# A change to a kernel

A Trainium2 kernel in raw Bass. Each change is traced through the code before it is run; then its result is given, and at the end why.

## The inputs

From the reference program:

~~~python
kernel_name = 'mk_cond_seq_d2_seqx_r2_dd6e07'
~~~

The reference program's inputs, by name, type and shape:

~~~text
x: float32 [8, 1024, 512]
cond_2048: float32 [8, 1024]
mask_BxS_ff1: float32 [8, 1024]
L0_cond_norm_w: float32 [512]
L0_cond_norm_b: float32 [512]
L0_cond_q_w: float32 [512, 512]
L0_cond_q_b: float32 [512]
L0_cond_k_w: float32 [512, 512]
L0_cond_k_b: float32 [512]
L0_cond_v_w: float32 [512, 512]
L0_cond_v_b: float32 [512]
L0_cond_emb_w: float32 [1024, 1024]
L0_cond_emb_b: float32 [1024]
L0_cond_sb_norm_w: float32 [512]
L0_cond_sb_norm_b: float32 [512]
L0_cond_out_w: float32 [512, 512]
L0_cond_out_b: float32 [512]
L1_cond_ln_g: float32 [512]
L1_cond_ln_b: float32 [512]
L1_cond_ada_w: float32 [1536, 1024]
L1_cond_ada_b: float32 [1536]
L1_cond_in_proj_w: float32 [2048, 512]
L1_cond_conv_w: float32 [1024, 4]
L1_cond_conv_b: float32 [1024]
L1_cond_x_proj_w: float32 [96, 1024]
L1_cond_dt_proj_w: float32 [1024, 64]
L1_cond_dt_proj_b: float32 [1024]
L1_cond_A_log: float32 [1024, 16]
L1_cond_D_param: float32 [1024]
L1_cond_out_proj_w: float32 [512, 1024]
~~~

## The kernel

This version passes the check below. Parts that the changes do not touch are left out, as marked.

~~~python
import numpy as np
from contextlib import ExitStack
import concourse.bass as bass
from concourse import mybir
from concourse.alu_op_type import AluOpType as ALU
F32 = mybir.dt.float32
F32R = mybir.dt.float32r
ACT = mybir.ActivationFunctionType
P = 128
B, T, D = 8, 1024, 512
H, HD = 16, 32
TE = 1024
DI, NS, DTR, DC = 1024, 16, 64, 4
XD = DTR + 2 * NS
NT = T // P
KD = D // P
KE = TE // P
ND = DI // P
HG = P // HD
G = D // P
TB = T // 512
DG = 2
DL = ND // DG
EPS = 1e-5
BIG = 1e6
TILES = HG * NT
HALF = NT // 2
LAG = 6
PRO = 10
COLS = {}
_at = 0
for _name, _n in (("nw", KD), ("nb", KD), ("qb", KD), ("kb", KD), ("sw", KD), ("sb", KD), ("lg", KD), ("lb", KD),
                  ("cw", ND * DC), ("cb", ND), ("dtb", ND), ("alog", ND * NS), ("mask", B * NT)):
    COLS[_name] = (_at, _n)
    _at += _n
NPAR = _at
class Signal:
    def __init__(self, sem, per, first=0):
        self.sem, self.per, self.first = sem, per, first
    def reach(self, eng, b, n, alone=False):
        eng.wait_ge(self.sem, b * self.per + (n + self.first))
        if alone:
            eng.nop(nofuse=True)
def build(nc, x, condT, mask, params, q_w, k_w, v_w, v_b, emb_w, emb_b, out_w, out_b,
          adaT, ada_b, inT, xpT, dtT, D_row, opT, out):
    ctx = ExitStack()
    with ctx:
        def sb(name, shape):
            return ctx.enter_context(nc.sbuf_tensor(name, shape, F32))
        def sig(name, per, first=0):
            return Signal(ctx.enter_context(nc.semaphore(name)), per, first)
        b_rows = nc.dram_tensor("b_rows", (NS, T), F32).ap()
        gate_rows = nc.dram_tensor("gate_rows", (B, D), F32).ap()
        x1_keep = nc.dram_tensor("x1_keep", (P, NT * D), F32).ap()
        area_xT = sb("area_xT", [P, KD, T])
        area_w1 = sb("area_w1", [P, KD * T])
        area_w2 = sb("area_w2", [P, KD * T])
        area_u = sb("area_u", [P, ND * T])
        area_dt = sb("area_dt", [P, DL * T])
        area_h = sb("area_h", [P, 2 * DL * T])
        area_s = sb("area_s", [P, 4 * T])
        area_acc = sb("area_acc", [P, NT * DI])
        xdT = sb("xdT", [P, T])
        xT = area_xT
        X = area_u[:, 0:NT * D].rearrange("p (n d) -> p n d", n=NT)
        Y = area_u[:, NT * D:2 * NT * D].rearrange("p (n d) -> p n d", n=NT)
# ... lines 67 to 69 left out
        V = area_acc[:, 4 * T:5 * T].rearrange("p (m c) -> p m c", m=NT)
        mask_add = area_acc[:, 5 * T:6 * T]
        yT = area_acc[:, 6 * T:6 * T + 2 * P].rearrange("p (r c) -> p r c", r=2)
        q_stack = ctx.enter_context(nc.sbuf_tensor("q_stack", [P, 2, T], F32R))
        k_stack = ctx.enter_context(nc.sbuf_tensor("k_stack", [P, 2, T], F32R))
        PT = area_h[:, :].rearrange("p (r m c) -> p r m c", r=2, m=NT)
        S = area_s[:, 0:3 * T].rearrange("p (r t) -> p r t", r=3)
        wq = area_s[:, 3 * T:3 * T + KD * P].rearrange("p (k c) -> p k c", k=KD)
        wk = area_s[:, 3 * T + KD * P:4 * T].rearrange("p (k c) -> p k c", k=KD)
        wv = area_w1[:, 0:KD * D].rearrange("p (k c) -> p k c", k=KD)
        wo = area_w1[:, KD * D:2 * KD * D].rearrange("p (k c) -> p k c", k=KD)
        wx = area_w2[:, :].rearrange("p (k c) -> p k c", k=KD)
        wz = area_w1[:, :].rearrange("p (k c) -> p k c", k=KD)
        wp = area_w2[:, :].rearrange("p (k c) -> p k c", k=ND)
        U = area_u[:, :].rearrange("p (n t) -> p n t", n=ND)
        dT = area_dt[:, :].rearrange("p (n t) -> p n t", n=DL)
        hs = area_h[:, :].rearrange("p (r n t) -> p r n t", r=2, n=DL)
        dbu = area_s[:, 0:2 * T].rearrange("p (r t) -> p r t", r=2)
        bb = area_s[:, 2 * T:4 * T].rearrange("p (r t) -> p r t", r=2)
        acc = area_acc[:, :].rearrange("p (n d) -> p n d", n=NT)
        XW = T + 8
# ... lines 91 to 100 left out
        def col(name, i, n=1):
            at = COLS[name][0]
            return par[:, at + i:at + i + n]
        ident = sb("ident", [P, P])
        vb_bc = area_w2[:, 0:D]
        ob_bc = area_w2[:, D:2 * D]
        gate_bc = sb("gate_bc", [P, D])
# ... lines 108 to 117 left out
        negmax = sb("negmax", [P, TILES])
        den = sb("den", [P, TILES])
# ... lines 120 to 131 left out
        ps = ctx.enter_context(nc.psum_tensor("ps", [P, 8, 512], F32))
        def banks(i, n=TB):
            return ps[:, i:i + n, :].rearrange("p a c -> p (a c)")
        s_par = sig("params_loaded", 0)
# ... lines 136 to 144 left out
        s_gate = sig("gate_stored", 0)
        s_x = sig("x_loaded", 16)
        s_mask = sig("mask_loaded", 16)
        s_wvo = sig("wv_wo_biases_loaded", 64)
# ... lines 149 to 154 left out
        s_gbc = sig("gate_broadcast", 16)
# ... lines 156 to 161 left out
            def __init__(self, n):
                self.stats = sig(f"{n}_stats", NT)
                self.mv = sig(f"{n}_mean_var", NT)
                self.small = sig(f"{n}_small_steps", 3)
                self.rstd = sig(f"{n}_rstd", 1)
                self.xhat = sig(f"{n}_xhat", NT)
                self.tp = sig(f"{n}_transposed", 2 * KD)
                self.ready = sig(f"{n}_ready", 2 * KD)
# ... lines 170 to 177 left out
        s_sc = sig("scores_ready", G * TILES, NT + 1)
        s_mx = sig("masked_and_max", G * TILES)
        s_ex = sig("exp_ready", G * TILES)
        s_pt = sig("probs_transposed", G * TILES * 2)
        s_pa = sig("probsT_copied_act", G * TILES)
        s_pv = sig("probsT_copied_dve", G * TILES)
        s_av = sig("av_ready", G * HG * 2)
        s_yc = sig("yT_copied", G * HG * 2)
        s_yt = sig("y_transposed", G * HG * 2)
        s_rd = sig("den_reciprocal", G * HG * 2)
        s_yn = sig("y_normalised", G * HG * 2)
# ... lines 189 to 208 left out
        UN = ND * NS
        s_dbu = sig("dbu_ready", UN, DL + 1)
# ... lines 211 to 214 left out
        s_zp = sig("z_projected", NT, 1)
        s_sz = sig("silu_z_ready", NT)
        s_yg = sig("gated", NT, 1)
        s_ygt = sig("gated_transposed", NT)
        s_yge = sig("gatedT_ready", NT)
        s_o = sig("ssm_out_projected", NT, 1)
        s_og = sig("out_gated", NT, 1)
# ... lines 222 to 224 left out
        def _(sp):
# ... lines 226 to 229 left out
            sp.dma_start(condc, condT.rearrange("(k p) b -> p k b", p=P)).then_inc(s_par.sem, 16)
            sp.dma_start(ebias[:, 0:2 * D], emb_b.partition_broadcast(B)).then_inc(s_par.sem, 16)
            sp.dma_start(ebias[:, 2 * D:5 * D], ada_b.partition_broadcast(B)).then_inc(s_par.sem, 16)
            sp.dma_start(wdt[0:DTR, :], dtT).then_inc(s_par.sem, 16)
            for k in range(KE):
                sp.dma_start(emb_st[:, k, :], emb_w[k * P:(k + 1) * P, :]).then_inc(s_emb.sem, 16)
                sp.dma_start(ada_st[k], adaT[k * P:(k + 1) * P, :]).then_inc(s_emb.sem, 16)
            sp.wait_ge(s_erb.sem, 1)
            sp.dma_start(gate_rows, erow[:, 4 * D:5 * D]).then_inc(s_gate.sem, 16)
            sp.wait_ge(s_gate.sem, 16)
            sp.wait_ge(s_pro.sem, PRO)
            with sp.Fori(0, B) as b:
                s_dbu.reach(sp, b, 0)
                sp.dma_start(X, x[bass.ds(b, 1), :, :].rearrange("a (n p) d -> p (a n) d", p=P)).then_inc(s_x.sem, 16)
                s_yg.reach(sp, b, 0)
                sp.dma_start(mask_add, mask[bass.ds(b, 1), :].rearrange("a t -> (a t)").partition_broadcast(P)
                             ).then_inc(s_mask.sem, 16)
                s_zp.reach(sp, b, 0)
                sp.dma_start(wv, v_w.rearrange("(k p) c -> p k c", p=P)).then_inc(s_wvo.sem, 16)
                sp.dma_start(wo, out_w.rearrange("(k p) c -> p k c", p=P)).then_inc(s_wvo.sem, 16)
                s_o.reach(sp, b, 0)
                sp.dma_start(vb_bc, v_b.partition_broadcast(P)).then_inc(s_wvo.sem, 16)
                sp.dma_start(ob_bc, out_b.partition_broadcast(P)).then_inc(s_wvo.sem, 16)
                s_og.reach(sp, b, 0)
                sp.dma_start(gate_bc[:, :], gate_rows[bass.ds(b, 1), :].rearrange("a t -> (a t)").partition_broadcast(P)
                             ).then_inc(s_gbc.sem, 16)
                with sp.Fori(0, G) as g:
                    s_qk.reach(sp, b, g * 2)
                    sp.dma_start(wq, q_w[:, bass.ds(g * P, P)].rearrange("(k p) c -> p k c", p=P)).then_inc(s_wqk.sem, 16)
                    sp.dma_start(wk, k_w[:, bass.ds(g * P, P)].rearrange("(k p) c -> p k c", p=P)).then_inc(s_wqk.sem, 16)
                    for j in range(HG):
                        s_sc.reach(sp, b, g * TILES + (j - 1) * NT)
                        for parts, stack, order, done in ((q_part, q_stack, (0, 0, 1, 1), 1), (k_part, k_stack, (0, 1, 0, 1), 2)):
                            if j == 0:
                                s_hi.reach(sp, b, g * 2 + done)
                                s_lo.reach(sp, b, g * 2 + done)
                            for c, part in enumerate(order):
                                sp.dma_start(stack[c * HD:(c + 1) * HD, j % 2, :].bitcast(F32),
                                             parts[part][j * HD:(j + 1) * HD, :]
                                             ).then_inc(s_stk[j % 2].sem, 16)
                s_xob.reach(sp, b, NT)
                s_vev.reach(sp, b, 2 * G)
                sp.dma_start(wx, inT[:, 0:DI].rearrange("(k p) c -> p k c", p=P)).then_inc(s_wx.sem, 16)
                s_av.reach(sp, b, G * HG * 2)
                sp.dma_start(wxp, xpT.rearrange("(k p) c -> p k c", p=P)).then_inc(s_xpd.sem, 16)
                sp.dma_start(D_bc, D_row.partition_broadcast(P)).then_inc(s_xpd.sem, 16)
                s_x1.reach(sp, b, NT)
                sp.dma_start(x1_keep, area_u[:, 0:NT * D]).then_inc(s_x1s.sem, 16)
# ... lines 278 to 283 left out
                for dg in range(DG):
                    with sp.Fori(0, NS // 2) as i:
                        for q in range(2):
                            s_dbu.reach(sp, b, i * (2 * DL) + DL * (dg * NS + q - 1))
                            sp.dma_start(bb[:, q, :], b_rows[bass.ds(i * 2 + q, 1), :].rearrange("a t -> (a t)")
                                         .partition_broadcast(P)).then_inc(s_bb[q].sem, 16)
                s_acc.reach(sp, b, DG * NS * NT)
                s_x1s.reach(sp, b, 16)
                for n in range(2):
                    sp.dma_start(x1t[:, n, :], x1_keep[:, n * D:(n + 1) * D]).then_inc(s_x1l[n].sem, 16)
                for n in range(NT):
                    s_oa.reach(sp, b, n + 1)
                    sp.dma_start(out[bass.ds(b, 1), n * P:(n + 1) * P, :].rearrange("a p d -> (a p) d"),
                                 res[:, n % 2, :]).then_inc(s_out[n % 2].sem, 16)
                    if n + 2 < NT:
# ... lines 299 to 302 left out
        def _(pool):
            pool.sem_inc(s_dbu.sem, s_dbu.first)
            pool.memset(ident[:, :], 0.0).then_inc(s_ones.sem, 1)
            pool.wait_ge(s_ones.sem, 1)
            pool.memset(wdt[DTR:P, :], 0.0).then_inc(s_ones.sem, 1)
            pool.wait_ge(s_ones.sem, 2)
            pool.memset(xdT[XD:P, :], 0.0).then_inc(s_ones.sem, 1)
            pool.wait_ge(s_ones.sem, 3)
            pool.affine_select(out=ident[:, :], in_=ident[:, :], compare_op=ALU.not_equal, fill=1.0, base=0,
                               pattern=[[-1, P]], channel_multiplier=1).then_inc(s_ones.sem, 1)
            pool.wait_ge(s_pro.sem, PRO)
            with pool.Fori(0, B) as b:
                s_wvo.reach(pool, b, 64)
                for n in range(NT):
                    n0.xhat.reach(pool, b, NT)
                    pool.tensor_tensor(X[:, n, :], X[:, n, :], ob_bc[:, :], ALU.add).then_inc(s_xob.sem, 1)
                for dg in range(DG):
                    for dl in range(DL):
                        n = dg * DL + dl
                        s_dt.reach(pool, b, n + 1)
                        if n == 0:
                            s_ut.reach(pool, b, NT)
                        pool.tensor_tensor(U[:, n, :], U[:, n, :], dT[:, dl, :], ALU.mult).then_inc(s_du.sem, 1)
                    with pool.Fori(0, NS // 2) as i:
                        for q in range(2):
                            for dl in range(DL):
                                k = (dg * NS + q) * DL + dl
                                if q == 0:
                                    s_du.reach(pool, b, dg * DL + dl + 1)
                                if dl == 0:
                                    s_bb[q].reach(pool, b, i * 16 + 16 * (dg * NS // 2 + 1))
                                s_h.reach(pool, b, i * (2 * DL) + k - 1)
                                pool.tensor_tensor(dbu[:, dl % 2, :], U[:, dg * DL + dl, :], bb[:, q, :], ALU.mult
                                                   ).then_inc(s_dbu.sem, 1)
        @block.scalar
        def _(act):
            act.wait_ge(s_par.sem, 16 * 5)
            nc.scalar.activation(silu_c, condc, ACT.Silu).then_inc(s_silc.sem, 1)
            nc.scalar.activation(negA[:, :], col("alog", 0, ND * NS), ACT.Exp).then_inc(s_ea.sem, 1)
            def norm_act(N, b, gains, shifts, func):
                N.small.reach(act, b, 2)
                nc.scalar.activation(rstd[:, :], rv[:, :], ACT.Sqrt).then_inc(N.rstd.sem, 1)
                for hf in range(2):
                    for k in range(KD):
                        N.tp.reach(act, b, hf * KD + k + 1, alone=True)
                        nc.scalar.activation(xT[:, k, hf * 512:(hf + 1) * 512], ps[:, hf * KD + k, :], func,
                                             scale=gains(k), bias=shifts(k)).then_inc(N.ready.sem, 1)
            act.wait_ge(s_pro.sem, PRO)
            with act.Fori(0, B) as b:
                norm_act(n0, b, lambda k: col("nw", k), lambda k: col("nb", k), ACT.Identity)
                nc.scalar.activation(warm[:, :], negA[:, 0:1], ACT.Exp).then_inc(s_warm.sem, 1)
                with act.Fori(0, G) as g:
                    for i, (part, name) in enumerate(((q_part, "qb"), (k_part, "kb"))):
                        s_qk.reach(act, b, g * 2 + i + 1, alone=True)
                        if i == 0:
                            for r in range(2):
                                s_stk[r].reach(act, b, g * 256, alone=True)
                        nc.scalar.activation(part[0].bitcast(F32R), banks(2 * i), ACT.Identity,
                                             bias=par[:, bass.ds(g + COLS[name][0], 1)]).then_inc(s_hi.sem, 1)
                    for s in range(TILES + 2):
                        if s < TILES:
                            s_mx.reach(act, b, g * TILES + s + 1)
                            nc.scalar.activation(S[:, s % 3, :], S[:, s % 3, :], ACT.Exp, scale=-1.0,
                                                 bias=negmax[:, s:s + 1], accum_out=den[:, s:s + 1]).then_inc(s_ex.sem, 1)
                        t = s - 2
                        if t >= 0:
                            s_pt.reach(act, b, g * (2 * TILES) + 2 * t + 2)
                            if t % HALF == 0:
                                half = t // HALF
                                if half >= 2:
                                    s_av.reach(act, b, g * (2 * HG) + half - 1)
                                elif half == 0:
                                    for r in range(2):
                                        s_out[r].reach(act, b, 0)
                            c = t % HALF
                            nc.scalar.activation(PT[:, (t // HALF) % 2, HALF:NT, c * P:(c + 1) * P],
                                                 ps[:, 4 + (2 * t + 1) % 3, :].rearrange("p (m c) -> p m c", m=HALF),
                                                 ACT.Copy).then_inc(s_pa.sem, 1)
                norm_act(n1, b, lambda k: gain0[:, bass.ds(b * KD + k, 1)], lambda k: shift0[:, bass.ds(b * KD + k, 1)],
                         ACT.Silu)
                norm_act(n2, b, lambda k: gain1[:, bass.ds(b * KD + k, 1)], lambda k: shift1[:, bass.ds(b * KD + k, 1)],
                         ACT.Identity)
                s_xz.reach(act, b, 1)
                for n in range(ND + 1):
                    if n < ND:
                        s_ip.reach(act, b, n + 1)
                        if n >= 2:
                            s_cv.reach(act, b, (DC - 1) * (n - 1))
                        nc.scalar.activation(xin[:, n % 2, DC - 1:DC - 1 + T], banks(2 * (n % 4)), ACT.Copy
                                             ).then_inc(s_xe.sem, 1)
                        if n >= 2:
                            s_u.reach(act, b, n - 1)
                        nc.scalar.activation(cv[:, n % 2, :], banks(2 * (n % 4)), ACT.Identity,
                                             scale=col("cw", n * DC + DC - 1), bias=col("cb", n)).then_inc(s_c0.sem, 1)
                    m = n - 1
                    if m >= 0:
# ... lines 399 to 402 left out
                s_xd.reach(act, b, 1)
                nc.scalar.activation(xdT[0:XD, :], banks(0)[0:XD, :], ACT.Copy).then_inc(s_xde.sem, 1)
                for dg in range(DG):
                    for dl in range(DL):
                        s_dm.reach(act, b, dg * DL + dl + 1)
                        nc.scalar.activation(dtmp[:, dl, :], dtmp[:, dl, :], ACT.Exp).then_inc(s_de.sem, 1)
                    for dl in range(DL):
                        s_de.reach(act, b, dg * DL + dl + 1)
                        nc.scalar.activation(dtmp[:, dl, :], dtmp[:, dl, :], ACT.Ln, bias=1.0).then_inc(s_dl.sem, 1)
                    nc.scalar.activation(warm[:, :], negA[:, 0:1], ACT.Exp).then_inc(s_warm.sem, 1)
                    s_dt.reach(act, b, (dg + 1) * DL, alone=True)
                    with act.Fori(0, NS // 2) as i:
# ... lines 415 to 421 left out
                for s in range(NT + 1):
                    if s < NT:
# ... lines 424 to 426 left out
                        elif s == 0:
                            s_acc.reach(act, b, DG * NS * NT)
                        nc.scalar.activation(sz[:, s % 2, :], banks(2 * (s % 2)), ACT.Silu).then_inc(s_sz.sem, 1)
                    t = s - 1
                    if t >= 0:
# ... lines 432 to 437 left out
        def _(dve):
# ... lines 439 to 450 left out
                def by_b(a):
                    return a[:, :].rearrange("p (b k) -> p k b", k=KD)
                def chan(name):
                    return col(name, 0, KD).unsqueeze(2).to_broadcast([P, KD, B])
# ... lines 455 to 484 left out
            with dve.Fori(0, B) as b:
                norm_dve(n0, b, X, lambda n: s_x.reach(dve, b, 16) if n == 0 else None)
                s_mask.reach(dve, b, 16)
                v.tensor_scalar(mask_add, mask_add, -1.0, BIG, ALU.add, ALU.mult).then_inc(s_madd.sem, 1)
                s_madd.reach(dve, b, 1)
                s_wvo.reach(dve, b, 64, alone=True)
                with dve.Fori(0, G) as g:
                    for i, (part, name) in enumerate(((q_part, "qb"), (k_part, "kb"))):
                        s_hi.reach(dve, b, g * 2 + i + 1)
                        v.scalar_tensor_tensor(out=part[1].bitcast(F32R), in0=banks(2 * i),
                                               scalar=par[:, bass.ds(g + COLS[name][0], 1)], in1=part[0],
                                               op0=ALU.add, op1=ALU.subtract).then_inc(s_lo.sem, 1)
                    s_v.reach(dve, b, g + 1)
                    v.tensor_tensor(V, banks(4).rearrange("p (m c) -> p m c", m=NT),
                                    vb_bc[:, bass.ds(g * P, P)].unsqueeze(1).to_broadcast([P, NT, P]), ALU.add
                                    ).then_inc(s_vev.sem, 1)
                    s_vev.reach(dve, b, g * 2 + 1)
                    v.tensor_tensor(V, V, par[:, bass.ds(b * NT + COLS["mask"][0], NT)].unsqueeze(2)
                                    .to_broadcast([P, NT, P]), ALU.mult).then_inc(s_vev.sem, 1)
                    for s in range(TILES + LAG):
                        if s < TILES:
                            s_sc.reach(dve, b, g * TILES + s + 1)
                            if s >= 3:
                                s_pt.reach(dve, b, g * (2 * TILES) + 2 * (s - 2))
                            dve.nop(nofuse=True)
                            v.tensor_tensor_reduce(out=S[:, s % 3, :], in0=banks(2 * (s % 2)), in1=mask_add,
                                                   scale=-1.0, scalar=3.0e38, op0=ALU.add, op1=ALU.min,
                                                   accum_out=negmax[:, s:s + 1]).then_inc(s_mx.sem, 1)
                        t = s - 2
                        if 0 <= t < TILES:
                            s_pt.reach(dve, b, g * (2 * TILES) + 2 * t + 1)
                            if t % HALF == 0:
                                half = t // HALF
                                if half >= 2:
                                    s_av.reach(dve, b, g * (2 * HG) + half - 1)
                                elif half == 0:
                                    for r in range(2):
                                        s_out[r].reach(dve, b, 0)
                            c = t % HALF
                            v.tensor_copy(PT[:, (t // HALF) % 2, 0:HALF, c * P:(c + 1) * P],
                                          ps[:, 4 + (2 * t) % 3, :].rearrange("p (m c) -> p m c", m=HALF)
                                          ).then_inc(s_pv.sem, 1)
                        t = s - 4
                        if 0 <= t < TILES and t % HALF == HALF - 1:
                            half = t // HALF
                            s_av.reach(dve, b, g * (2 * HG) + half + 1)
                            if half >= 2:
                                s_yt.reach(dve, b, g * (2 * HG) + half - 1)
                            v.tensor_copy(yT[:, half % 2, :], ps[:, 7, (half % 2) * P:(half % 2 + 1) * P]
                                          ).then_inc(s_yc.sem, 1)
                            s_ex.reach(dve, b, g * TILES + t + 1)
                            v.reciprocal(rden[:, t - 3:t + 1], den[:, t - 3:t + 1]).then_inc(s_rd.sem, 1)
                        t = s - 6
                        if t >= 0 and t % HALF == HALF - 1:
                            half = t // HALF
                            j, hf = half // 2, half % 2
                            s_yt.reach(dve, b, g * (2 * HG) + half + 1)
                            s_rd.reach(dve, b, g * (2 * HG) + half + 1)
                            v.tensor_tensor(Y[:, hf * HALF:(hf + 1) * HALF, bass.ds(g * P + j * HD, HD)],
                                            ps[:, 7, 2 * P + (half % 2) * P:2 * P + (half % 2 + 1) * P]
                                            .rearrange("p (c l) -> p c l", l=HD),
                                            rden[:, t - 3:t + 1].unsqueeze(2).to_broadcast([P, HALF, HD]), ALU.mult
                                            ).then_inc(s_yn.sem, 1)
                s_yn.reach(dve, b, G * HG * 2)
                norm_dve(n1, b, Y, lambda n: None)
                for n in range(NT):
# ... lines 551 to 567 left out
                for n in range(NT):
                    s_ut.reach(dve, b, n + 1)
                    v.tensor_tensor(acc[:, n, :], banks(4 + 2 * (n % 2)), D_bc[:, :], ALU.mult).then_inc(s_ai.sem, 1)
                s_ai.reach(dve, b, NT)
                s_cn.reach(dve, b, 1)
# ... lines 573 to 586 left out
                    def scan(r, q, dl):
                        k = (dg * NS + r) * DL + dl
                        s_da.reach(dve, b, k + 1)
                        s_dbu.reach(dve, b, k + 1)
                        if dl == 0:
                            s_ht.reach(dve, b, NT * (dg * NS + r - 1))
                        v.tensor_tensor_scan(out=hs[:, q, dl, :], data0=banks(2 * (dl % 2)), data1=dbu[:, dl % 2, :],
                                             initial=0.0, op0=ALU.mult, op1=ALU.add).then_inc(s_h.sem, 1)
                    def add(r, n):
                        k = (dg * NS + r) * NT + n
                        s_ht.reach(dve, b, k + 1)
                        s_acc.reach(dve, b, k + 1 - NT)
                        part = acc[:, n, dg * 512:(dg + 1) * 512]
                        c_col = C_nat[:, n, r:r + 1] if isinstance(r, int) else C_nat[:, n, bass.ds(r, 1)]
                        v.scalar_tensor_tensor(out=part, in0=ps[:, 4 + n % 4, :], scalar=c_col, in1=part,
                                               op0=ALU.mult, op1=ALU.add).then_inc(s_acc.sem, 1)
                    def scan_and_add(r, q):
                        for dl in range(DL):
                            scan(r, q, dl)
                            add(r - 1, 2 * dl)
                            add(r - 1, 2 * dl + 1)
# ... lines 608 to 617 left out
                for s in range(NT + 2):
                    if s < NT:
                        s_sz.reach(dve, b, s + 1)
                        v.tensor_tensor(acc[:, s, :], acc[:, s, :], sz[:, s % 2, :], ALU.mult).then_inc(s_yg.sem, 1)
                    t = s - 2
                    if t >= 0:
# ... lines 624 to 626 left out
                        v.tensor_tensor(res[:, t % 2, :], ps[:, 6 + t % 2, :], gate_bc[:, :], ALU.mult
                                        ).then_inc(s_og.sem, 1)
                        s_og.reach(dve, b, t + 1)
                        s_x1l[t % 2].reach(dve, b, 16 * (t // 2 + 1))
# ... lines 631 to 633 left out
        def _(pe):
# ... lines 635 to 638 left out
            pe.sem_inc(s_o.sem, s_o.first)
            def mm(out, lhsT, rhs, k, last):
                return nc.tensor.matmul(out, lhsT, rhs, start=(k == 0), stop=(k == last))
            pe.wait_ge(s_silc.sem, 1)
# ... lines 643 to 654 left out
            def norm_pe(N, b):
                for hf in range(2):
                    N.xhat.reach(pe, b, (hf + 1) * HALF)
                    for k in range(KD):
                        for c in range(HALF):
                            last = nc.tensor.transpose(ps[:, hf * KD + k, c * P:(c + 1) * P],
                                                       xhat[:, hf * HALF + c, k * P:(k + 1) * P], ident[:, :])
                        last.then_inc(N.tp.sem, 1)
            with pe.Fori(0, B) as b:
                s_og.reach(pe, b, 0)
                norm_pe(n0, b)
                n0.ready.reach(pe, b, 2 * KD)
                s_wvo.reach(pe, b, 64, alone=True)
                with pe.Fori(0, G) as g:
                    s_wqk.reach(pe, b, g * 32 + 32)
                    for w, bank in ((wq, 0), (wk, 2)):
                        for th in range(TB):
                            for k in range(KD):
                                last = mm(ps[:, bank + th, :], w[:, k, :], xT[:, k, th * 512:(th + 1) * 512], k, KD - 1)
                        last.then_inc(s_qk.sem, 1)
                    for n in range(NT):
                        for k in range(KD):
                            last = mm(ps[:, 4 + n // 4, (n % 4) * P:(n % 4 + 1) * P], xT[:, k, n * P:(n + 1) * P],
                                      wv[:, k, bass.ds(g * P, P)], k, KD - 1)
                    last.then_inc(s_v.sem, 1)
                    s_lo.reach(pe, b, g * 2 + 2)
                    for s in range(TILES + LAG):
                        if s < TILES:
                            j, n = s // NT, s % NT
                            if n == 0:
                                s_stk[j % 2].reach(pe, b, g * 256 + 128 * (j // 2 + 1))
                            if s >= 2:
                                s_mx.reach(pe, b, g * TILES + s - 1)
                            for th in range(TB):
                                last = mm(ps[:, 2 * (s % 2) + th, :], q_stack[:, j % 2, n * P:(n + 1) * P],
                                          k_stack[:, j % 2, th * 512:(th + 1) * 512], 0, 0)
                            last.then_inc(s_sc.sem, 1)
                        t = s - 2
                        if 0 <= t < TILES:
                            s_ex.reach(pe, b, g * TILES + t + 1)
                            if t == 0:
                                s_vev.reach(pe, b, g * 2 + 2)
                            for c in range(2):
                                unit = 2 * t + c
                                if unit >= 3:
                                    if unit % 2:
                                        s_pv.reach(pe, b, g * TILES + (unit - 3) // 2 + 1)
                                    else:
                                        s_pa.reach(pe, b, g * TILES + (unit - 3) // 2 + 1)
                                for m in range(HALF):
                                    last = nc.tensor.transpose(ps[:, 4 + unit % 3, m * P:(m + 1) * P],
                                                               S[:, t % 3, (c * HALF + m) * P:(c * HALF + m + 1) * P],
                                                               ident[:, :])
                                last.then_inc(s_pt.sem, 1)
                        t = s - 4
                        if 0 <= t < TILES and t % HALF == HALF - 1:
                            half = t // HALF
                            s_pv.reach(pe, b, g * TILES + t + 1)
                            s_pa.reach(pe, b, g * TILES + t + 1)
                            if half:
                                s_yn.reach(pe, b, g * (2 * HG) + half)
                            j = half // 2
                            for m in range(NT):
                                for c in range(HG):
                                    last = mm(ps[c * HD:(c + 1) * HD, 7, (half % 2) * P:(half % 2 + 1) * P],
                                              V[:, m, j * HD:(j + 1) * HD], PT[:, half % 2, m, c * P:(c + 1) * P],
                                              m, NT - 1)
                            last.then_inc(s_av.sem, 1)
                        t = s - 6
                        if t >= 0 and t % HALF == HALF - 1:
                            half = t // HALF
                            s_yc.reach(pe, b, g * (2 * HG) + half + 1)
                            nc.tensor.transpose(ps[:, 7, 2 * P + (half % 2) * P:2 * P + (half % 2 + 1) * P],
                                                yT[:, half % 2, :], ident[:, :]).then_inc(s_yt.sem, 1)
                s_yn.reach(pe, b, G * HG * 2)
                norm_pe(n1, b)
                for n in range(NT):
                    n1.ready.reach(pe, b, KD * (n // HALF + 1))
                    for k in range(KD):
                        last = mm(ps[:, n, :], xT[:, k, n * P:(n + 1) * P], wo[:, k, :], k, KD - 1)
                    last.then_inc(s_op.sem, 1)
                norm_pe(n2, b)
                n2.ready.reach(pe, b, 2 * KD)
                s_wx.reach(pe, b, 16)
                for n in range(ND):
                    if n >= 4:
                        s_c0.reach(pe, b, n - 3)
                    for th in range(TB):
                        for k in range(KD):
                            last = mm(ps[:, 2 * (n % 4) + th, :], wx[:, k, n * P:(n + 1) * P],
                                      xT[:, k, th * 512:(th + 1) * 512], k, KD - 1)
                    last.then_inc(s_ip.sem, 1)
# ... lines 747 to 790 left out
                for s in range(NT + 2):
                    if s < NT:
                        if s >= 2:
                            s_sz.reach(pe, b, s - 1)
                        for c in range(2):
                            for k in range(KD):
                                last = mm(ps[:, 2 * (s % 2) + c, :], xT[:, k, s * P:(s + 1) * P],
                                          wz[:, k, c * 512:(c + 1) * 512], k, KD - 1)
                        last.then_inc(s_zp.sem, 1)
                    t = s - 1
                    if 0 <= t < NT:
# ... lines 802 to 809 left out
                    if t >= 0:
# ... lines 811 to 815 left out
                        for k in range(ND):
                            last = mm(ps[:, 6 + t % 2, :], ygT[:, t % 2, k, :], wp[:, k, :], k, ND - 1)
                        last.then_inc(s_o.sem, 1)
    return nc
def kernel(**inputs):
    import concourse.bacc as bacc
    from concourse.bass_utils import run_bass_kernel_spmd
    def get(name):
        return np.asarray(inputs[name])
    def cols(a):
        return a.reshape(-1, P).T
# ... lines 827 to 829 left out
    mask = get("mask_BxS_ff1")
# ... lines 831 to 847 left out
    args = [nc.dram_tensor(name, a.shape, mybir.dt.from_np(a.dtype), kind="ExternalInput").ap()
            for name, a in arrays.items()]
    args.append(nc.dram_tensor("out", (B, T, D), F32, kind="ExternalOutput").ap())
# ... lines 851 to 854 left out
~~~

## The check

Each version is built for the chip and then run in the instruction-level simulator with its race detector on. The run must end, and the outputs must be finite and agree with the reference within bounds. A version can fail by a data race, a semaphore race, a deadlock, NaN or inf, wrong values, a read of memory that it has not written, or a refusal by the build. The simulator fills memory that was never written with NaN and refuses most reads of bytes that still belong to an earlier tile.

## Change 1, to the kernel above

~~~diff
--- before.py
+++ after.py
@@ -25,7 +25,10 @@
 BIG = 1e6
 TILES = HG * NT
 HALF = NT // 2
-LAG = 6
+SR = 4
+M_LAG, T_LAG, A_LAG = 1, 3, 4
+C_LAG = A_LAG + HALF - 1
+Y_LAG = C_LAG + 1
 PRO = 10
 COLS = {}
 _at = 0
@@ -73,9 +76,9 @@
         q_stack = ctx.enter_context(nc.sbuf_tensor("q_stack", [P, 2, T], F32R))
         k_stack = ctx.enter_context(nc.sbuf_tensor("k_stack", [P, 2, T], F32R))
         PT = area_h[:, :].rearrange("p (r m c) -> p r m c", r=2, m=NT)
-        S = area_s[:, 0:3 * T].rearrange("p (r t) -> p r t", r=3)
-        wq = area_s[:, 3 * T:3 * T + KD * P].rearrange("p (k c) -> p k c", k=KD)
-        wk = area_s[:, 3 * T + KD * P:4 * T].rearrange("p (k c) -> p k c", k=KD)
+        S = area_s[:, 0:SR * T].rearrange("p (r t) -> p r t", r=SR)
+        wq = area_w2[:, 2 * D:2 * D + KD * P].rearrange("p (k c) -> p k c", k=KD)
+        wk = area_w2[:, 2 * D + KD * P:2 * D + 2 * KD * P].rearrange("p (k c) -> p k c", k=KD)
         wv = area_w1[:, 0:KD * D].rearrange("p (k c) -> p k c", k=KD)
         wo = area_w1[:, KD * D:2 * KD * D].rearrange("p (k c) -> p k c", k=KD)
         wx = area_w2[:, :].rearrange("p (k c) -> p k c", k=KD)
@@ -239,20 +242,7 @@
             sp.wait_ge(s_gate.sem, 16)
             sp.wait_ge(s_pro.sem, PRO)
             with sp.Fori(0, B) as b:
-                s_dbu.reach(sp, b, 0)
-                sp.dma_start(X, x[bass.ds(b, 1), :, :].rearrange("a (n p) d -> p (a n) d", p=P)).then_inc(s_x.sem, 16)
-                s_yg.reach(sp, b, 0)
-                sp.dma_start(mask_add, mask[bass.ds(b, 1), :].rearrange("a t -> (a t)").partition_broadcast(P)
-                             ).then_inc(s_mask.sem, 16)
-                s_zp.reach(sp, b, 0)
-                sp.dma_start(wv, v_w.rearrange("(k p) c -> p k c", p=P)).then_inc(s_wvo.sem, 16)
-                sp.dma_start(wo, out_w.rearrange("(k p) c -> p k c", p=P)).then_inc(s_wvo.sem, 16)
-                s_o.reach(sp, b, 0)
-                sp.dma_start(vb_bc, v_b.partition_broadcast(P)).then_inc(s_wvo.sem, 16)
-                sp.dma_start(ob_bc, out_b.partition_broadcast(P)).then_inc(s_wvo.sem, 16)
-                s_og.reach(sp, b, 0)
-                sp.dma_start(gate_bc[:, :], gate_rows[bass.ds(b, 1), :].rearrange("a t -> (a t)").partition_broadcast(P)
-                             ).then_inc(s_gbc.sem, 16)
+                s_o.reach(sp, b, 0, alone=True)
                 with sp.Fori(0, G) as g:
                     s_qk.reach(sp, b, g * 2)
                     sp.dma_start(wq, q_w[:, bass.ds(g * P, P)].rearrange("(k p) c -> p k c", p=P)).then_inc(s_wqk.sem, 16)
@@ -311,7 +301,22 @@
             pool.affine_select(out=ident[:, :], in_=ident[:, :], compare_op=ALU.not_equal, fill=1.0, base=0,
                                pattern=[[-1, P]], channel_multiplier=1).then_inc(s_ones.sem, 1)
             pool.wait_ge(s_pro.sem, PRO)
+            pool.wait_ge(s_gate.sem, 16)
             with pool.Fori(0, B) as b:
+                s_dbu.reach(pool, b, 0, alone=True)
+                pool.dma_start(X, x[bass.ds(b, 1), :, :].rearrange("a (n p) d -> p (a n) d", p=P)).then_inc(s_x.sem, 16)
+                s_yg.reach(pool, b, 0, alone=True)
+                pool.dma_start(mask_add, mask[bass.ds(b, 1), :].rearrange("a t -> (a t)").partition_broadcast(P)
+                             ).then_inc(s_mask.sem, 16)
+                s_zp.reach(pool, b, 0, alone=True)
+                pool.dma_start(wv, v_w.rearrange("(k p) c -> p k c", p=P)).then_inc(s_wvo.sem, 16)
+                pool.dma_start(wo, out_w.rearrange("(k p) c -> p k c", p=P)).then_inc(s_wvo.sem, 16)
+                s_o.reach(pool, b, 0, alone=True)
+                pool.dma_start(vb_bc, v_b.partition_broadcast(P)).then_inc(s_wvo.sem, 16)
+                pool.dma_start(ob_bc, out_b.partition_broadcast(P)).then_inc(s_wvo.sem, 16)
+                s_og.reach(pool, b, 0, alone=True)
+                pool.dma_start(gate_bc[:, :], gate_rows[bass.ds(b, 1), :].rearrange("a t -> (a t)").partition_broadcast(P)
+                             ).then_inc(s_gbc.sem, 16)
                 s_wvo.reach(pool, b, 64)
                 for n in range(NT):
                     n0.xhat.reach(pool, b, NT)
@@ -359,12 +364,13 @@
                                 s_stk[r].reach(act, b, g * 256, alone=True)
                         nc.scalar.activation(part[0].bitcast(F32R), banks(2 * i), ACT.Identity,
                                              bias=par[:, bass.ds(g + COLS[name][0], 1)]).then_inc(s_hi.sem, 1)
-                    for s in range(TILES + 2):
-                        if s < TILES:
-                            s_mx.reach(act, b, g * TILES + s + 1)
-                            nc.scalar.activation(S[:, s % 3, :], S[:, s % 3, :], ACT.Exp, scale=-1.0,
-                                                 bias=negmax[:, s:s + 1], accum_out=den[:, s:s + 1]).then_inc(s_ex.sem, 1)
-                        t = s - 2
+                    for s in range(M_LAG, TILES + T_LAG):
+                        t = s - M_LAG
+                        if t < TILES:
+                            s_mx.reach(act, b, g * TILES + t + 1)
+                            nc.scalar.activation(S[:, t % SR, :], S[:, t % SR, :], ACT.Exp, scale=-1.0,
+                                                 bias=negmax[:, t:t + 1], accum_out=den[:, t:t + 1]).then_inc(s_ex.sem, 1)
+                        t = s - T_LAG
                         if t >= 0:
                             s_pt.reach(act, b, g * (2 * TILES) + 2 * t + 2)
                             if t % HALF == 0:
@@ -376,7 +382,7 @@
                                         s_out[r].reach(act, b, 0)
                             c = t % HALF
                             nc.scalar.activation(PT[:, (t // HALF) % 2, HALF:NT, c * P:(c + 1) * P],
-                                                 ps[:, 4 + (2 * t + 1) % 3, :].rearrange("p (m c) -> p m c", m=HALF),
+                                                 ps[:, 5, :].rearrange("p (m c) -> p m c", m=HALF),
                                                  ACT.Copy).then_inc(s_pa.sem, 1)
                 norm_act(n1, b, lambda k: gain0[:, bass.ds(b * KD + k, 1)], lambda k: shift0[:, bass.ds(b * KD + k, 1)],
                          ACT.Silu)
@@ -501,16 +507,17 @@
                     s_vev.reach(dve, b, g * 2 + 1)
                     v.tensor_tensor(V, V, par[:, bass.ds(b * NT + COLS["mask"][0], NT)].unsqueeze(2)
                                     .to_broadcast([P, NT, P]), ALU.mult).then_inc(s_vev.sem, 1)
-                    for s in range(TILES + LAG):
-                        if s < TILES:
-                            s_sc.reach(dve, b, g * TILES + s + 1)
-                            if s >= 3:
-                                s_pt.reach(dve, b, g * (2 * TILES) + 2 * (s - 2))
+                    for s in range(M_LAG, TILES + Y_LAG):
+                        t = s - M_LAG
+                        if t < TILES:
+                            s_sc.reach(dve, b, g * TILES + t + 1)
+                            if t >= SR:
+                                s_pt.reach(dve, b, g * (2 * TILES) + 2 * (t - SR + 1))
                             dve.nop(nofuse=True)
-                            v.tensor_tensor_reduce(out=S[:, s % 3, :], in0=banks(2 * (s % 2)), in1=mask_add,
+                            v.tensor_tensor_reduce(out=S[:, t % SR, :], in0=banks(2 * (t % 2)), in1=mask_add,
                                                    scale=-1.0, scalar=3.0e38, op0=ALU.add, op1=ALU.min,
-                                                   accum_out=negmax[:, s:s + 1]).then_inc(s_mx.sem, 1)
-                        t = s - 2
+                                                   accum_out=negmax[:, t:t + 1]).then_inc(s_mx.sem, 1)
+                        t = s - T_LAG
                         if 0 <= t < TILES:
                             s_pt.reach(dve, b, g * (2 * TILES) + 2 * t + 1)
                             if t % HALF == 0:
@@ -522,26 +529,26 @@
                                         s_out[r].reach(dve, b, 0)
                             c = t % HALF
                             v.tensor_copy(PT[:, (t // HALF) % 2, 0:HALF, c * P:(c + 1) * P],
-                                          ps[:, 4 + (2 * t) % 3, :].rearrange("p (m c) -> p m c", m=HALF)
+                                          ps[:, 4, :].rearrange("p (m c) -> p m c", m=HALF)
                                           ).then_inc(s_pv.sem, 1)
-                        t = s - 4
+                        t = s - C_LAG
                         if 0 <= t < TILES and t % HALF == HALF - 1:
                             half = t // HALF
                             s_av.reach(dve, b, g * (2 * HG) + half + 1)
                             if half >= 2:
                                 s_yt.reach(dve, b, g * (2 * HG) + half - 1)
-                            v.tensor_copy(yT[:, half % 2, :], ps[:, 7, (half % 2) * P:(half % 2 + 1) * P]
+                            v.tensor_copy(yT[:, half % 2, :], ps[:, 6 + half % 2, 0:P]
                                           ).then_inc(s_yc.sem, 1)
                             s_ex.reach(dve, b, g * TILES + t + 1)
                             v.reciprocal(rden[:, t - 3:t + 1], den[:, t - 3:t + 1]).then_inc(s_rd.sem, 1)
-                        t = s - 6
+                        t = s - Y_LAG
                         if t >= 0 and t % HALF == HALF - 1:
                             half = t // HALF
                             j, hf = half // 2, half % 2
                             s_yt.reach(dve, b, g * (2 * HG) + half + 1)
                             s_rd.reach(dve, b, g * (2 * HG) + half + 1)
                             v.tensor_tensor(Y[:, hf * HALF:(hf + 1) * HALF, bass.ds(g * P + j * HD, HD)],
-                                            ps[:, 7, 2 * P + (half % 2) * P:2 * P + (half % 2 + 1) * P]
+                                            ps[:, 6 + half % 2, P:2 * P]
                                             .rearrange("p (c l) -> p c l", l=HD),
                                             rden[:, t - 3:t + 1].unsqueeze(2).to_broadcast([P, HALF, HD]), ALU.mult
                                             ).then_inc(s_yn.sem, 1)
@@ -678,7 +685,7 @@
                                       wv[:, k, bass.ds(g * P, P)], k, KD - 1)
                     last.then_inc(s_v.sem, 1)
                     s_lo.reach(pe, b, g * 2 + 2)
-                    for s in range(TILES + LAG):
+                    for s in range(TILES + Y_LAG):
                         if s < TILES:
                             j, n = s // NT, s % NT
                             if n == 0:
@@ -689,43 +696,41 @@
                                 last = mm(ps[:, 2 * (s % 2) + th, :], q_stack[:, j % 2, n * P:(n + 1) * P],
                                           k_stack[:, j % 2, th * 512:(th + 1) * 512], 0, 0)
                             last.then_inc(s_sc.sem, 1)
-                        t = s - 2
+                        t = s - T_LAG
                         if 0 <= t < TILES:
                             s_ex.reach(pe, b, g * TILES + t + 1)
                             if t == 0:
                                 s_vev.reach(pe, b, g * 2 + 2)
                             for c in range(2):
-                                unit = 2 * t + c
-                                if unit >= 3:
-                                    if unit % 2:
-                                        s_pv.reach(pe, b, g * TILES + (unit - 3) // 2 + 1)
-                                    else:
-                                        s_pa.reach(pe, b, g * TILES + (unit - 3) // 2 + 1)
+                                if t:
+                                    (s_pa if c else s_pv).reach(pe, b, g * TILES + t)
                                 for m in range(HALF):
-                                    last = nc.tensor.transpose(ps[:, 4 + unit % 3, m * P:(m + 1) * P],
-                                                               S[:, t % 3, (c * HALF + m) * P:(c * HALF + m + 1) * P],
+                                    last = nc.tensor.transpose(ps[:, 4 + c, m * P:(m + 1) * P],
+                                                               S[:, t % SR, (c * HALF + m) * P:(c * HALF + m + 1) * P],
                                                                ident[:, :])
                                 last.then_inc(s_pt.sem, 1)
-                        t = s - 4
-                        if 0 <= t < TILES and t % HALF == HALF - 1:
-                            half = t // HALF
-                            s_pv.reach(pe, b, g * TILES + t + 1)
-                            s_pa.reach(pe, b, g * TILES + t + 1)
-                            if half:
-                                s_yn.reach(pe, b, g * (2 * HG) + half)
+                        t = s - A_LAG
+                        if HALF - 1 <= t < TILES + HALF - 1:
+                            half, step = (t - HALF + 1) // HALF, (t - HALF + 1) % HALF
                             j = half // 2
-                            for m in range(NT):
+                            if step == 0:
+                                s_pv.reach(pe, b, g * TILES + (half + 1) * HALF)
+                                s_pa.reach(pe, b, g * TILES + (half + 1) * HALF)
+                                if half >= 2:
+                                    s_yn.reach(pe, b, g * (2 * HG) + half - 1)
+                            for m in range(step * 2, step * 2 + 2):
                                 for c in range(HG):
-                                    last = mm(ps[c * HD:(c + 1) * HD, 7, (half % 2) * P:(half % 2 + 1) * P],
+                                    last = mm(ps[c * HD:(c + 1) * HD, 6 + half % 2, 0:P],
                                               V[:, m, j * HD:(j + 1) * HD], PT[:, half % 2, m, c * P:(c + 1) * P],
                                               m, NT - 1)
-                            last.then_inc(s_av.sem, 1)
-                        t = s - 6
+                            if step == HALF - 1:
+                                last.then_inc(s_av.sem, 1)
+                        t = s - Y_LAG
                         if t >= 0 and t % HALF == HALF - 1:
                             half = t // HALF
                             s_yc.reach(pe, b, g * (2 * HG) + half + 1)
-                            nc.tensor.transpose(ps[:, 7, 2 * P + (half % 2) * P:2 * P + (half % 2 + 1) * P],
-                                                yT[:, half % 2, :], ident[:, :]).then_inc(s_yt.sem, 1)
+                            nc.tensor.transpose(ps[:, 6 + half % 2, P:2 * P], yT[:, half % 2, :], ident[:, :]
+                                                ).then_inc(s_yt.sem, 1)
                 s_yn.reach(pe, b, G * HG * 2)
                 norm_pe(n1, b)
                 for n in range(NT):
~~~

### Trace

1. The hunks in order.
 - Constants: `LAG` becomes `SR = 4`, `M_LAG = 1`, `T_LAG = 3`, `A_LAG = 4`, `C_LAG = 7`, `Y_LAG = 8`.
 - Views: `S` covers all of `area_s` in 4 slots; `wq` moves to columns 1024:1536 and `wk` to 1536:2048 of `area_w2`.
 - SP loop head: seven DMAs and the waits on `s_dbu`, `s_yg`, `s_zp`, `s_og` leave; `s_o` stays.
 - Pool: waits on `s_gate`, then issues those DMAs at its own loop head.
 - ACT: exp at s-1, probability copy at s-3 from bank 5.
 - DVE: masking at s-1 into `t % SR`, copy from bank 4, `yT` copy at s-7 from bank 6+half%2, Y at s-8.
 - PE: transposes into banks 4 and 5 at s-3, AV spread over four steps into bank 6 or 7, y transpose at s-8.

2. Capacity and bounds. S ends at 4*1024 = 4096, the width of `area_s`. `wk` ends at 2048 of 4096 columns in `area_w2`. is replaced by: `vb_bc` is 0:512 and `ob_bc` 512:1024, so neither overlaps `wq` or `wk`. No allocation changes.

3. Can the `wq` load overwrite `wp` still in use? `wp` lies over all of `area_w2`. `s_o` has per 8 and first 1, so `s_o.reach(sp, b, 0)` waits for 8b+1, which needs all eight output projections of batch b-1. Those are the last `wp` reads. In later groups `s_qk.reach(sp, b, g * 2)` covers the earlier projections.

4. Can the `wx` load overwrite `wq`/`wk` in use? SP waits `s_vev.reach(sp, b, 2 * G)`. The last `s_vev` follows `s_v` of g=3, and PE issues that projection after the q and k ones; the Trainium skill, on TensorE, says matmuls complete in program order. The load is behind the reads. `s_xob` at 8 also implies that Pool saw `s_wvo` complete, so the bias DMAs have landed.

5. S against `dbu` and `bb`. Slot 3 now covers `bb[:, 1]`. In batch b, SP reaches the bb loads only after `s_av` at 32 and `s_x1`; the last AV follows all transposes. In the other direction, DVE writes slot 3 in batch b+1 after its scans, which waited for every `s_dbu`, so Pool has finished reading `bb`. Ordered both ways.

6. The moved DMAs. SP used to reach them after its `s_oa` waits at the end of the previous batch; Pool has none. Each now rests on its own wait.
 - X: `s_dbu.reach(pool, b, 0)` waits b*128+5 (4*2... DL=4, first 5; UN=128). That unit is checked in step 7.

7. The `s_dbu` period against its increments: Pool increments DG*NS*DL = 2*16*4 = 128 per batch, and UN = ND*NS = 8*16 = 128. They agree, so X waits for all U reads by Pool. PE's U reads precede `s_ut` and `s_dt`, both waited for by Pool. Whether `x1t`, `sz`, `ygT` or `res` lie in `area_u` is in lines left out; the `s_out` waits before the `PT` writes place `res` in `area_h`.

8. `mask_add` is columns 5120:6144, exactly `acc[:, 5, :]`. `s_yg` at 8b+1 means eight gatings are done, but PE transposes row 5 after its gating. Is that read finished? PE handles t=5 at s=6, before the z projection of s=7. The eighth gating waits for the eighth `s_sz`, which needs the eighth `s_zp`, and that matmul is behind the row 5 transposes. The chain closes, given that the left-out transpose lines sit at t = s-1 as the printed header shows.

9. `wv`/`wo` wait for all eight `s_zp`, the last `wz` readers. `vb_bc`/`ob_bc` wait for `s_o`. `gate_bc` waits for all eight `s_og`, the DVE multiplies that read it. `gate_rows` is covered by `pool.wait_ge(s_gate.sem, 16)`. Plain DMAs without cast are legal from Pool. No tail instruction of batch b-1 needs Pool after its last `dbu`, so these waits form no cycle. `s_wvo` totals 64 per batch and is waited at the full count only.

10. S reuse. DVE tile t=4 waits for `s_pt` at 2, both transposes of tile 0; t=17 waits 28, tiles 0 to 13; t=31 waits 56, tiles 0 to 27. Right for four slots. At the next group tiles 0 to 3 have no wait, but DVE already waited for `s_av` of half 7, which follows tile 31's transposes.

11. Banks 4 and 5. At t=0 PE waits `s_vev` g*2+2, so V has been read out. At t=1, c=0 waits `s_pv` 1 and c=1 waits `s_pa` 1; at t=31 each waits 31. DVE waits `s_pt` 2t+1 for bank 4, ACT 2t+2 for bank 5. The next group's V projection follows the half 7 AV, which waited for 32 of both.

12. AV. Half 0: t=3..6, s=7..10, m = 0,1 then 2,3, 4,5, 6,7. Half 4: s=23..26. Half 7: s=35..38, t=34 < 35. The loop ends at s=39, where the half 7 y transpose runs. Start is set at m=0 only.

13. Does another start clear an open AV group? The y transpose of half h is at s=4h+11, after its AV ended at 4h+10; half h+1 then accumulates in the other bank, and half h+2 starts at 4h+15. Scores and probability transposes use banks 0 to 5. The four c groups are in separate quadrants, which the Trainium skill's PSUM page calls independent.

14. Banks 6 and 7 against DVE. Half 2 waits `s_yn` 1, half 7 waits 6: Y of half-2 has been read. Halves 0 and 1 of the next group follow `s_lo` and `s_vev`, DVE work queued after its last Y on a strict FIFO. The `yT` copy waits `s_av`, the y transpose waits `s_yc`, Y waits `s_yt`.

15. PT reuse. Half 2's copies wait `s_av` 1, now incremented at step 3 only, so all of half 0's reads are over. ACT in the next group passes `s_qk`, behind the last AV on PE.

16. Deadlock. PE at s waits for mx of tile s-2 (DVE iteration s-1), exp of tile s-3 (ACT s-2), copies of tile s-4 (both s-1), and `s_yc` (DVE s-1). DVE at s needs scores from PE s-1, and transposes, AV and y transpose from PE s. For half 0, PE 10 gives `s_av`, DVE 10 gives `s_yc`, PE 11 gives `s_yt`, DVE 11 gives Y. Every edge points to an earlier point; at s=39 both sides end.

17. Forecast. No printed line yields a fault. The riskiest new access is the `mask_add` load from Pool over `acc[:, 5, :]`, closed by `s_yg.reach(pool, b, 0, alone=True)` through `s_zp`; next is the early X load, whose overlap with tail buffers depends partly on unseen views. The version is expected to pass, and a data race is the remaining risk.

Verdict before the run: it passes the check (chance of passing: 85 in 100).

### Result

The version passed the check.

## Why change 1 passed

A near version failed with a data race:

~~~text
RaceCondition: Single-core race (core 0)
READ(gate_rows) without proper synchronization with prior op WRITE(gate_rows) that updates gate_stored to 16, but this READ only waited on gate_stored >= 0. Both are SDMA packets (numbered per (queue, engine) ring, over the whole run, in the order their producers registered them): prior is packets on HWDGE queue of SP (qSPDynamicHW) engines 0,1,2,3,4,5,6,7 (#21 on engine 0); current is packets on SWDGE queue 0 (qPoolDynamic) engines 0,1,2,3,4,5,6,7,8,9,10,11,12,13,14,15 (#6 on engine 0): different DMA queues, and nothing but a waited semaphore orders packets across queues. Remedy: wait the ear [cut]
[cut]
~~~

From that version to this one (the hunks that bear on the fault; 8 others are left out):

~~~diff
--- before.py
+++ after.py
@@ -300,4 +302,5 @@
                                pattern=[[-1, P]], channel_multiplier=1).then_inc(s_ones.sem, 1)
             pool.wait_ge(s_pro.sem, PRO)
+            pool.wait_ge(s_gate.sem, 16)
             with pool.Fori(0, B) as b:
                 s_dbu.reach(pool, b, 0, alone=True)
~~~

The easiest place to break was a wait left on the wrong engine. In the kernel before the change SP both writes `gate_rows` from `erow` and reads it back into `gate_bc`, and `sp.wait_ge(s_gate.sem, 16)` between them orders the two. Change 1 moves the read to Pool's queue, where an SP wait holds nothing back. The line that keeps it right is `pool.wait_ge(s_gate.sem, 16)`, ahead of Pool's `Fori`.

The near version has `pool.wait_ge(s_pro.sem, PRO)` and no gate wait. Its message names exactly this pair: the write that brings `gate_stored` to 16 on SP's queue, and a read on `qPoolDynamic` that "only waited on gate_stored >= 0". The deciding rule is in the message, that nothing but a waited semaphore orders packets across queues. The Trainium skill's DMA page agrees: a DMA that reads what an earlier one wrote must wait for its full completion count.

The other moved loads carry their own waits on Pool (`s_dbu`, `s_yg`, `s_zp`, `s_o`). The new attention schedule is held by `s_pv`/`s_pa` at `g * TILES + t` for banks 4 and 5, and by `s_yn` at `half - 1` and `s_yc` for banks 6 and 7. Eight further hunks between the near version and this one are not printed, and the part of the message shown blames nothing but the `gate_rows` pair.

The trace in hindsight. The forecast was right. Step 9 decided it: it names `pool.wait_ge(s_gate.sem, 16)` as the cover for `gate_rows`, though in one short sentence, and step 17 ranks the `mask_add` load as riskiest instead. Recounted and right: X waits for 128b+5, tile 31 waits for `s_pt` 56, half 7's AV runs at s=35 to 38, and its y transpose at s=39. Step 7 rests on left-out lines for `x1t`, `sz`, `ygT` and on a guess that `res` lies in `area_h`; step 8 rests on the unprinted gated transposes. The pass makes a race there unlikely in the simulator and settles nothing about the chip.

To carry over. When a DMA moves to another engine's queue, list every wait the old engine had passed before it, those ahead of the loop included, and check that the new engine's own waits cover, directly or through a chain, each one that the DMA still needs, above all the full count of the write for a DRAM buffer the old queue wrote.
